# A change to a kernel

A Trainium2 kernel in raw Bass. Each change is traced through the code before it is run; then its result is given, and at the end why.

## The inputs

The reference program's inputs, by name, type and shape:

~~~text
x: float32 [32, 32, 512]
ctx_1024: float32 [32, 257, 512]
mask_1x1xSxS2_bk0: bool [1, 1, 32, 257]
L0_xattn_Wq: float32 [512, 512]
L0_xattn_bq: float32 [512]
L0_xattn_Wk: float32 [512, 512]
L0_xattn_bk: float32 [512]
L0_xattn_Wv: float32 [512, 512]
L0_xattn_bv: float32 [512]
L0_attn_u: float32 [512, 16]
L0_attn_v: float32 [512, 16]
L0_attn_decay_logit: float32 [16]
L0_attn_alpha_logit: float32 [16]
L0_attn_k_base_gate_logit: float32 []
L0_attn_k_base_kernel: float32 [4]
L0_attn_proj_w: float32 [512, 512]
L0_attn_proj_b: float32 [512]
L0_attn_norm1_w: float32 [512]
L0_attn_norm2_w: float32 [512]
L0_attn_mlp_w1: float32 [512, 2048]
L0_attn_mlp_b1: float32 [2048]
L0_attn_mlp_w2: float32 [2048, 512]
L0_attn_mlp_b2: float32 [512]
L0_ffn_Wq: float32 [512, 512]
L0_ffn_Wk: float32 [512, 512]
L0_ffn_Wv: float32 [512, 512]
L0_ffn_Wo: float32 [512, 512]
L0_ffn_g1: float32 [512]
L0_ffn_b1: float32 [512]
L0_ffn_g2: float32 [512]
L0_ffn_b2: float32 [512]
L0_ffn_Wg: float32 [512, 8]
L0_ffn_W1: float32 [8, 512, 256]
L0_ffn_W2: float32 [8, 256, 512]
L1_xattn_wq: float32 [512, 512]
L1_xattn_wk: float32 [512, 512]
L1_xattn_wv: float32 [512, 512]
L1_xattn_wo_w: float32 [512, 512]
L1_xattn_wo_b: float32 [512]
L1_attn_Wq: float32 [512, 512]
L1_attn_bq: float32 [512]
L1_attn_Wk: float32 [512, 512]
L1_attn_bk: float32 [512]
L1_attn_Wv: float32 [512, 512]
L1_attn_bv: float32 [512]
L1_attn_Wo: float32 [512, 512]
L1_attn_bo: float32 [512]
L1_attn_J_attn: float32 [16, 32, 32]
L1_attn_lambda_attn: float32 []
L1_ffn_router_w: float32 [512, 8]
L1_ffn_w1: float32 [8, 512, 512]
L1_ffn_w2: float32 [8, 512, 512]
L1_ffn_shared_gate_up: float32 [512, 1024]
L1_ffn_shared_down: float32 [512, 512]
L1_ffn_shared_gate_w: float32 [512, 1]
~~~

## The kernel

This version passes the check below. Parts that the changes do not touch are left out, as marked.

~~~python
from contextlib import ExitStack
import numpy as np
import concourse.bass as bass
from concourse import mybir
ALU = mybir.AluOpType
ACT = mybir.ActivationFunctionType
AX_X = mybir.AxisListType.X
F32 = mybir.dt.float32
F32R = mybir.dt.float32r
U8 = mybir.dt.uint8
U32 = mybir.dt.uint32
I32 = mybir.dt.int32
P = 128
D = 512
C = D // P
BATCH, SEQ = 32, 32
TOK = BATCH * SEQ
T = TOK // P
PB = P // SEQ
G = TOK // 512
TG = T // G
KEYS = 257
KT = 2
HEADS, DK = 16, 32
HG = 4
R = 16
E = 8
NW = 2
NCT, NCK = 7, 5
NC4 = 2
NVR = 2
NR = 2
NCL = (C - 1) * BATCH + P
NTMP = 4
# ... lines 35 to 40 stand in the diff
SCL = {"decay": (0, R), "alpha": (R, R), "gate": (2 * R, 1), "kern": (2 * R + 1, 4), "lam": (2 * R + 5, 1)}
NSCL = 2 * R + 6
SML = {"uv": (0, 2 * R)}
NSML = 2 * R
SPL = {"wg": (0, E), "router": (E, E + 1), "bk0": (2 * E + 1, 1)}
# ... lines 46 to 49 left out
NCON = 7 * P + E * E + PB + 1
def constants():
    con = np.zeros((P, NCON), np.float32)
    j, i = np.meshgrid(np.arange(P), np.arange(P), indexing="ij")
    same = (j // SEQ) == (i // SEQ)
# ... lines 55 to 59 left out
    con[:, 6 * P:7 * P] = np.where(k > q, -1e30, 0.0)
    e, f = np.meshgrid(np.arange(E), np.arange(E), indexing="ij")
    con[:, 7 * P:7 * P + E * E] = (f < e).astype(np.float32).reshape(1, -1)
    con[:, -1 - PB:-1] = (np.arange(P)[:, None] // SEQ) == np.arange(PB)
    con[:, -1] = np.arange(P) % SEQ
# ... lines 65 to 70 stand in the diff
    con[:, 0:P] = k < m
    con[:, P:2 * P] = 1.0
    con[:, 2 * P:2 * P + T] = P * np.arange(T)
    con[:, 2 * P + T:] = np.arange(NT)
    return con
# ... lines 76 to 91 stand in the diff
class Jobs:
    def __init__(self):
        self.ready, self.bank, self.drain, self.frees, self.last, self.hi = {}, {}, {}, {}, {}, {}
        self.at, self.count, self.owner = 0, {"act": 0, "dve": 0}, [None] * 8
    def add(self, key, drain, banks=1, unit=None, split=False, at=None):
        self.at = self.at + -self.at % banks if at is None else at
        b = self.at % 8
        before = [self.owner[x] for x in range(b, b + banks) if self.owner[x] is not None]
        need = {}
        for k in before:
            eng, n = self.drain[k]
            need[eng] = max(need.get(eng, 0), n)
        self.frees[key] = need
        for x in range(b, b + banks):
            self.owner[x] = key
        self.at = (b + banks) % 8
        self.bank[key] = b
        self.ready[key] = len(self.ready) + 1
        self.count[drain] += 1
        self.drain[key] = (drain, self.count[drain])
        if split:
            assert drain == "dve"
            self.hi[key] = len(self.hi) + 1
        if unit is not None:
            self.last[unit] = self.ready[key]
def plan():
    J = Jobs()
# ... lines 119 to 127 left out
    def features(name, eng, unit, g, split=False):
# ... lines 129 to 135 left out
    def rows(name):
# ... lines 137 to 230 left out
        if t >= 1:
            J.add(("o5", t - 1), "dve", banks=4, split=True)
    turn(lambda t: J.add(("x5", t), "dve", unit="4.o"), "t8", lambda g: features(("sg",), "act", "5.gate", g))
    rows("rrow")
    for m in range(C):
# ... lines 236 to 244 stand in the diff
            J.add(("m1", i), "act", unit=f"6.w1.{i}")
        if i + 1 < NT:
            J.add(("xt", i + 1), "dve", split=True)
        if i >= 1:
# ... lines 249 to 258 stand in the diff
            return stack.enter_context(nc.sbuf_tensor(name, shape, dt))
        def sem(name):
            return stack.enter_context(nc.semaphore(name))
        X = sb("X", [P, T, D])
        H = sb("H", [P, T, D])
        h_at = nc.sbuf_base - 4 * T * D
        pool_area = sb("pool_area", [P, 4 * 4096])
# ... lines 266 to 283 left out
        T1, B1 = (T1h, T1l), (B1h, B1l)
        W = sb("W", [P, NW, C, D])
        SCP = sb("SCP", [P, NTMP, D])
        clh = nc.alloc_sbuf_tensor_at("clh", [P, NCL], F32R, offset=nc.sbuf_base - 4 * 2 * D)
        cll = nc.alloc_sbuf_tensor_at("cll", [P, NCL], F32R, offset=nc.sbuf_base - 4 * D)
        XN = sb("XN", [P, 2, D])
        vec = sb("vec", [P, len(VEC), C])
        row = sb("row", [P, NR, D])
        scl = sb("scl", [P, NSCL])
# ... lines 293 to 298 stand in the diff
        half = sb("half", [P, R])
        bns = sb("bns", [P, 6])
        mv = sb("mv", [P, T, 2])
        ve = sb("ve", [P, T, 3])
        rs = sb("rs", [P, T, 2])
        tiny = sb("tiny", [P, 16, 64])
# ... lines 305 to 308 left out
        PL = sb("PL", [P, 2, PB])
        idx = sb("idx", [P, TOP, T], U32)
        eid = sb("eid", [1, NT], I32)
        PS = stack.enter_context(nc.psum_tensor("PS", [P, 8, 512], F32))
        def area(first, *shape):
            n = int(np.prod(shape))
            v = pool_area[:, first:first + n]
            names = " ".join("abcd"[:len(shape)])
            return v if len(shape) == 1 else v.rearrange(f"p ({names}) -> p {names}", **{k: s for k, s in zip("abcd", shape)})
        A0, A1, A2, A3 = (area(4096 * i, C, TOK) for i in range(4))
        A2t, A3t = (area(4096 * i, T, D) for i in (2, 3))
        XNf = XN[:, :, :].rearrange("p a b -> p (a b)")
# ... lines 321 to 327 stand in the diff
        dis_ = jb[:, :, :].rearrange("p a b -> p (a b)")[:, 0:NDIS]
        ident = cst[:, 0:P]
        convm = cst[:, CON["shift"][0]:CON["shift"][0] + P]
        def con_(name):
            a, n = CON[name]
            return cst[:, a:a + n]
        def d_(name):
            a, n = DIS[name]
            return dis_[:, a:a + n]
# ... lines 337 to 342 left out
            return scl[:, a:a + n]
        def bc(ap, *shape):
            return ap.to_broadcast(shape)
        ready = sem("ready")
# ... lines 347 to 353 stand in the diff
        sel_ready = sem("sel_ready")
        idx_ready = sem("idx_ready")
        eid_ready = sem("eid_ready")
# ... lines 357 to 364 stand in the diff
        w_split = sem("w_split")
        tmp_ready = sem("tmp_ready")
        high = sem("high")
        row_in = [sem(f"row_in{i}") for i in range(NR)]
# ... lines 369 to 419 left out
        tmps = {}
# ... lines 421 to 423 left out
        ring = [key for key in J.hi if key[0] == "h1"]
        silu_done = lambda i: J.drain["m1", i][1]
        y_copied = lambda i: J.drain["m2", i][1]
        def banks(key, n=1):
            b = J.bank[key]
            return PS[:, b, :] if n == 1 else PS[:, b:b + n, :]
# ... lines 430 to 452 left out
        for shape in ([(C, KEYS)] * 2 + [(KT, D)] * 2 + [(C, KT * P)] * NC4 + [(C, KEYS)] * 2 + [(KT, D)] * 2):
# ... lines 454 to 469 left out
        AT = area(2 * 4096, T, P)
        HH = A3t
        def tok(t):
            return slice(t * P, (t + 1) * P)
# ... lines 474 to 492 stand in the diff
        def low_w(u):
            s = slot(u)
            return Wl[:, s, :, :] if s < NW else W6l[:, s - NW, :, :]
        block = stack.enter_context(nc.Block())
        @block.sync
# ... lines 498 to 516 stand in the diff
                sp.dma_start(row[:, i % NR, :], rows[i:i + 1, :].to_broadcast([P, D])).then_inc(row_in[i % NR], 16)
            sp.dma_start(cst[:, :], con).then_inc(cst_in, 16)
            for t in range(T):
                sp.dma_start(X[:, t, :], x[t]).then_inc(x_in[t], 16)
            sp.dma_start(vec[:, :, :], vecs).then_inc(const_in, 16)
# ... lines 522 to 524 left out
            sp.dma_start(sml[:, :, :], small).then_inc(const_in, 16)
            sp.dma_start(sc[:, 0:NSPLW], small2).then_inc(const_in, 16)
            sp.dma_start(jb[:, :, :], jbd).then_inc(const_in, 16)
            for j in range(PB):
                sp.dma_start(mk8[j * SEQ:(j + 1) * SEQ, :], mask).then_inc(const_in, 16)
            load_row(0)
            load_row(1)
            def load_ct(i):
                if i == CT_EARLY:
                    sp.wait_ge(ready, J.ready["q", G - 1, C - 1])
# ... lines 535 to 540 left out
                sp.dma_start(CT[i % NCT], ctx_t[i]).then_inc(ctx_t_in[i % NCT], 16)
            def load_ck(i):
# ... lines 543 to 548 left out
                sp.dma_start(CK[i % NCK][:, 0:KT, :], ctx[i, 0:KT * P, :].rearrange("(k p) d -> p k d", p=P)).then_inc(ctx_in[i % NCK], 16)
            def load_cl(t):
                if t >= 2:
                    sp.wait_ge(ready, J.ready["u", t - 2])
                sp.dma_start(CL[t % 2], ctx[t * PB:(t + 1) * PB, KT * P, :]).then_inc(cl_in[t % 2], 16)
# ... lines 554 to 574 left out
            sp.wait_ge(dve_drained, J.drain["t6", T - 1][1])
            sp.wait_ge(ready, J.ready["h2", 3, G - 1, C - 1])
            sp.dma_start(ctxl, ctx_last).then_inc(last_in, 16)
            sp.wait_ge(ready, J.ready["o2", 3, T - 1, 1])
            for b in range(BATCH):
                if b >= NC4:
                    sp.wait_ge(ct_split, b - NC4 + 2)
                sp.dma_start(CT4[b % NC4], ctx_t[b, :, :, 0:KT * P]).then_inc(ctx4_in[b % NC4], 16)
                if b == 1:
                    sp.wait_ge(act_drained, J.drain["vl",][1])
# ... lines 585 to 592 left out
                if NC4 <= b < NC4 + NT:
                    sp.dma_start(xs_dram[b - NC4], Z).then_inc(zeroed, 16)
            v = BATCH - 1
            sp.wait_ge(ready, J.ready["o4", v - NVR])
            sp.dma_start(vrow[0:1, v % NVR, :], VL[v:v + 1, :]).then_inc(vrow_in[v % NVR], 16)
            for u in range(28, TILE0):
# ... lines 599 to 632 stand in the diff
        def _(pe):
            def wait_banks(key):
                for eng, n in J.frees[key].items():
                    pe.wait_ge(drained[eng], n)
            def wait_unit(name):
                u = UNIT[name]
                pe.wait_ge(w_split, u + 1)
                return high_w(u), low_w(u)
# ... lines 641 to 654 left out
            def feature_major(name, w, src, g, ms=range(C)):
                for m in ms:
                    wait_banks(name + (g, m))
                    for c in range(C):
                        mm = split_product(banks(name + (g, m)), cut(w, slice(None), c, slice(m * P, (m + 1) * P)),
                                           cut(src, slice(None), c, grp(g)), c == 0, c == C - 1)
                    mm.then_inc(ready, 1)
            def token_major(key, w, src, t, chunks=range(C)):
                wait_banks(key)
                for c in chunks:
                    mm = split_product(banks(key), cut(src, slice(None), c, tok(t)), cut(w, slice(None), c, slice(None)),
                                       c == chunks[0], c == chunks[-1])
                mm.then_inc(ready, 1)
            def turn(product, name, first=None, xn=xn):
# ... lines 669 to 672 left out
                for t in range(T - LAG, T):
                    if t == T - TAIL and first is not None:
                        wait((name, TG - 1))
                        first()
                    transpose_tile(name, t, xn, XNB[name])
                wait((name, T - 1))
# ... lines 679 to 695 left out
            def wait(key):
                pe.wait_ge(*after(key))
# ... lines 698 to 903 left out
            for b in range(BATCH + 1):
# ... lines 905 to 940 left out
                if b >= 1:
                    wait(("l4", v))
                    wait(("v4", v, 1))
# ... lines 944 to 958 left out
            wait(("o4", BATCH - 1))
            turn(lambda t: token_major(("x4", t), wo4, T1, t), "t7", lambda: feature_major(("q5",), wait_unit("4.q"), T1, 0))
            feature_major(("q5",), wait_unit("4.q"), T1, 1)
# ... lines 962 to 964 left out
            wait(("k5", G - 1, C - 1))
            for g in range(G):
                for m in range(C):
                    wait_banks(("qj", g, m))
                    nc.tensor.matmul(banks(("qj", g, m)), jb[:, m, :], A2[:, m, grp(g)], start=True, stop=True).then_inc(ready, 1)
# ... lines 970 to 972 left out
            wait(("v5", T - 1))
            wait(("qj", G - 1, C - 1))
# ... lines 975 to 981 left out
            def out5(t):
                wait(("o5", t))
                token_major(("x5", t), wo5, T1, t)
            turn(out5, "t8", lambda: feature_major(("sg",), wait_unit("5.gate"), T1, 0), lambda t: H[:, t, :])
            per_token_rows("rrow", T1, "router")
# ... lines 987 to 993 stand in the diff
            at = banks(("pos",))[:, 0:T * E]
            n_of = banks(("pos",))[:, T * E:T * E + E]
            sel = tiny[:, 5, :]
            nc.tensor.matmul(at, d_("earlier"), sel, start=True, stop=False)
            for t in range(T - 1):
                nc.tensor.matmul(at[:, (t + 1) * E:].rearrange("p (t e) -> p t e", e=E), d_("ones"),
                                 bc(sel[:, t * E:(t + 1) * E].unsqueeze(1), P, T - 1 - t, E), start=False, stop=t == T - 2)
# ... lines 1001 to 1009 stand in the diff
                    mm = nc.tensor.transpose(banks(key)[:, c * P:(c + 1) * P], src[:, c * P:(c + 1) * P], ident)
                mm.then_inc(ready, 1)
            def tile_product(key, unit, pair, i):
                w = wait_unit(unit)
# ... lines 1014 to 1018 left out
            def transpose_in(i):
                pe.wait_ge(xs_in[i % NXS], 16 * (i // NXS + 1))
                transpose_rows(("xt", i), XS[:, i % NXS, :])
            transpose_in(0)
            for i in range(NT + 1):
                if i < NT:
                    wait(("xt", i))
                    tile_product(("m1", i), f"6.w1.{i}", (XTh, XTl), i)
                if i + 1 < NT:
                    transpose_in(i + 1)
                if i >= 1:
                    wait(("mt", i - 1))
                    tile_product(("m2", i - 1), f"6.w2.{i - 1}", (HTh, HTl), i - 1)
# ... lines 1032 to 1041 stand in the diff
            def step(ins):
                own[0] += 1
                ins.then_inc(act_step, 1)
# ... lines 1045 to 1051 stand in the diff
                    act.wait_ge(ready, J.last["5.up"])
                nc.scalar.copy(high_w(u), raw(u)).then_inc(w_high, 1)
            def next_after(name):
                split_high(UNIT[name] + NW)
            def drain_features(name, dst, scale=1.0, groups=range(G)):
                for g in groups:
                    for m in range(C):
                        act.wait_ge(ready, J.ready[name + (g, m)])
                        nc.scalar.activation(dst[:, m, grp(g)], banks(name + (g, m)), ACT.Copy, scale=scale).then_inc(act_drained, 1)
            def drain_rows(name, n):
                for g in range(G):
                    act.wait_ge(ready, J.ready[name, g])
                    nc.scalar.copy(XNf[0:n, grp(g)], banks((name, g))[0:n, :]).then_inc(act_drained, 1)
            def high_transposes(name, t, high_part=T1h):
                act.wait_ge(ready, J.ready[name, t])
                nc.scalar.copy(high_part[:, :, tok(t)], banks((name, t)).rearrange("p (c n) -> p c n", c=C)).then_inc(high, 1)
            def high_scaled(name, t, dst, w, b, before):
                act.wait_ge(ready, J.ready[name, t])
                free = before if t < NTMP else (name, t - NTMP)
                if free is not None:
                    act.wait_ge(dve_drained, J.drain[free][1])
                for c in range(C):
                    step(nc.scalar.activation(SCP[:, t % NTMP, c * P:(c + 1) * P], banks((name, t))[:, c * P:(c + 1) * P], ACT.Identity,
                                              scale=w[:, c:c + 1], bias=0.0 if b is None else b[:, c:c + 1]))
                act.wait_ge(act_step, own[0])
                nc.scalar.copy(dst[:, :, tok(t)], SCP[:, t % NTMP, :].rearrange("p (c n) -> p c n", c=C)).then_inc(high, 1)
            def high_of_tmp(key, i, dst):
                act.wait_ge(tmp_ready, tmps[key])
                nc.scalar.copy(dst, SCP[:, i % NTMP, :].rearrange("p (c n) -> p c n", c=C) if len(dst.shape) == 3 else SCP[:, i % NTMP, :]).then_inc(high, 1)
            def high_after_func(name, func, bias, groups=range(G)):
                keys = [name + (g, m) for g in groups for m in range(C)]
                for i in range(len(keys) + 1):
                    if i < len(keys):
# ... lines 1085 to 1087 left out
                        if n >= NTMP:
                            act.wait_ge(dve_drained, J.drain[ring[n - NTMP]][1])
# ... lines 1090 to 1092 left out
                    if i >= 1:
# ... lines 1094 to 1096 left out
                        nc.scalar.copy(B1h[:, key[-1], grp(key[-2])], SCP[:, n % NTMP, :]).then_inc(high, 1)
                    before = mine
            def high_values(name, v):
                act.wait_ge(ready, J.ready[name, v])
                src = banks((name, v), 4)[:, :, 0:P].rearrange("p j (h q) -> p j h q", h=C)
# ... lines 1102 to 1120 left out
            for t in range(T + 1):
                if t < T:
                    act.wait_ge(bias_ready, soft["s", t])
                    nc.scalar.activation(P1[:, t % 2, :], banks(("s", t))[:, 0:KEYS], ACT.Exp, bias=tiny[:, 2 + t % 2, 0:1],
                                         scale=float(D) ** -0.5, accum_out=tiny[:, 4 + t % 2, 0:1]).then_inc(act_drained, 1)
# ... lines 1126 to 1166 left out
            for t in range(T + 1):
                if t < T:
# ... lines 1169 to 1172 left out
                    nc.scalar.activation(SCP[:, t % 2, :].rearrange("p (l n) -> p l n", l=HG), bk[:, :, 0:P], ACT.Copy,
                                         scale=float(DK) ** -0.5).then_inc(act_drained, 1)
# ... lines 1175 to 1249 left out
            def drain_tanh(n, b, dst, th, g):
                for m in range(C):
                    act.wait_ge(ready, J.ready[n, g, m])
                    step(nc.scalar.activation(dst[:, m, grp(g)], banks((n, g, m)), ACT.Identity, bias=v_(b)[:, m:m + 1]))
                    nc.scalar.activation(th[:, m, grp(g)], banks((n, g, m)), ACT.Tanh, bias=v_(b)[:, m:m + 1]).then_inc(act_drained, 1)
# ... lines 1255 to 1262 left out
            act.wait_ge(zeroed, 16 * NT)
# ... lines 1264 to 1267 left out
            for g in range(G):
                for m in range(C):
                    act.wait_ge(ready, J.ready["qj", g, m])
                    nc.scalar.activation(QJ[:, m, grp(g)], banks(("qj", g, m)), ACT.Copy, scale=tiny[:, 11, 0:1]).then_inc(act_drained, 1)
            next_after("4.v")
            for t in range(T + 1):
                if t < T:
                    act.wait_ge(bias_ready, soft["s5", t])
                    nc.scalar.activation(SCP[:, t % 2, :], SCP[:, t % 2, :], ACT.Exp).then_inc(exp_ready, 1)
# ... lines 1277 to 1280 left out
            def gate_silu(g, ms=range(C)):
                for m in ms:
                    act.wait_ge(ready, J.ready["sg", g, m])
                    nc.scalar.activation(A2[:, m, grp(g)], banks(("sg", g, m)), ACT.Silu).then_inc(act_drained, 1)
            gate_silu(0)
            for t in range(T - TAIL, T):
# ... lines 1287 to 1317 stand in the diff
        @block.gpsimd
        def _(pool):
            def power(name, n=1):
                for t in range(T):
                    pool.wait_ge(base_ready, powers[name, t])
                    nc.gpsimd.tensor_tensor(rs[:, t, 0:n], ve[:, t, 0:n], half[:, 0:n], ALU.pow).then_inc(power_ready, 1)
            def add_row(name, dst, reader, first):
                i = ROW.index(name)
                pool.wait_ge(row_in[i % NR], 16 * (i // NR + 1))
                for t in range(T):
                    pool.wait_ge(reader, first + t + 1)
                    nc.gpsimd.tensor_tensor(dst[:, t, :], dst[:, t, :], r_(name), ALU.add).then_inc(bias_added, 1)
# ... lines 1330 to 1348 left out
            pool.wait_ge(zeroed, 16 * NT)
            pool.wait_ge(idx_ready, 1)
            rows_in = xs_dram.rearrange("i p d -> (i p) d")
            for t in range(T):
# ... lines 1353 to 1366 stand in the diff
            def link(ins):
                steps[0] += 1
                ins.then_inc(dve_step, 1)
                dve.wait_ge(dve_step, steps[0])
# ... lines 1371 to 1387 left out
            def norm(name, job, src, t):
# ... lines 1389 to 1391 left out
                xt = XN[:, t % 2, :]
                if name == "n8":
                    nc.vector.tensor_scalar(H[:, t, :], X[:, t, :], mv[:, t, 0:1], rs[:, t, 0:1],
                                            ALU.subtract, ALU.mult).then_inc(xn_ready, 1)
                elif name == "n3":
                    nc.vector.tensor_scalar(xt, H[:, t, :], rs[:, t, 0:1], None, ALU.mult).then_inc(xn_ready, 1)
                elif name == "n2":
                    link(nc.vector.tensor_scalar(H[:, t, :], X[:, t, :], mv[:, t, 0:1], rs[:, t, 0:1], ALU.subtract, ALU.mult))
                    nc.vector.tensor_scalar(HH[:, t, :], H[:, t, :], rs[:, t, 1:2], None, ALU.mult).then_inc(qk_scaled, 1)
                elif name == "n4":
                    link(nc.vector.tensor_scalar(H[:, t, :], X[:, t, :], mv[:, t, 0:1], rs[:, t, 0:1], ALU.subtract, ALU.mult))
                    nc.vector.tensor_scalar(xt, H[:, t, :], rs[:, t, 1:2], None, ALU.mult).then_inc(xn_ready, 1)
                else:
                    nc.vector.tensor_scalar(xt, src[:, t, :], mv[:, t, 0:1], rs[:, t, 0:1],
                                            ALU.subtract, ALU.mult).then_inc(xn_ready, 1)
            def turn(drain_product, name, job, src, drain_tile, first=None):
                for t in range(T):
# ... lines 1409 to 1411 left out
                    dve.wait_ge(dve_drained, J.drain[done][1])
# ... lines 1413 to 1423 left out
            def split_low(u):
                if u >= len(UNITS):
                    return
                dve.wait_ge(w_high, u + 1)
                nc.vector.tensor_tensor(low_w(u), raw(u), high_w(u).bitcast(F32), ALU.subtract).then_inc(w_split, 1)
            def next_after(name):
                split_low(UNIT[name] + NW)
            def low(key, pair, at, src=None, bias=None):
                dve.wait_ge(high, J.hi[key])
                hi, lo = pair[0][at], pair[1][at]
                src = banks(key) if src is None else src
                if len(hi.shape) == 3:
                    src = src.rearrange("p (c n) -> p c n", c=C)
# ... lines 1437 to 1448 left out
            def low_values(name, v):
                dve.wait_ge(high, J.hi[name, v])
                src = banks((name, v), 4)[:, :, 0:P].rearrange("p j (h q) -> p j h q", h=C)
# ... lines 1452 to 1499 left out
            link(nc.vector.tensor_scalar(dec[:, 2, :], dec[:, 1, :], con_("pos"), None, ALU.mult))
# ... lines 1501 to 1627 left out
            def route(name, cols, renorm):
# ... lines 1629 to 1632 left out
                src = banks((name,))[:, 0:T * cols].rearrange("p (t e) -> p t e", e=cols)
# ... lines 1634 to 1646 left out
                link(nc.vector.tensor_tensor(rank_in[:, 1, :, :], rank_in[:, 1, :, :], bc(con_("before").unsqueeze(1), P, T, E * E), ALU.mult))
# ... lines 1648 to 1662 left out
            def weighted(key, t, e):
                dve.wait_ge(ready, J.ready[key])
                nc.vector.scalar_tensor_tensor(X[:, t, :], banks(key), cw[:, t, e:e + 1], X[:, t, :],
                                               ALU.mult, ALU.add).then_inc(dve_drained, 1)
# ... lines 1667 to 1702 left out
            for b in range(BATCH):
# ... lines 1704 to 1706 left out
                for k in range(KT):
                    dve.wait_ge(ready, J.ready["v4", b, k])
                    nc.vector.tensor_copy(Vb[b % 2][:, k, :], banks(("v4", b, k))).then_inc(dve_drained, 1)
# ... lines 1710 to 1712 left out
                nc.vector.tensor_tensor(S, banks(("s4", b), 4)[:, :, 0:KEYS], bc(mk[:, :].unsqueeze(1), P, C, KEYS), ALU.mult).then_inc(dve_drained, 1)
                dve.wait_ge(dve_drained, J.drain["s4", b][1])
# ... lines 1715 to 1721 left out
                nc.vector.tensor_tensor(S, S, bc(tiny[:, 1, 8:8 + C].unsqueeze(2), P, C, KEYS), ALU.mult).then_inc(prob_ready, 1)
# ... lines 1723 to 1727 left out
            turn(out4_drain, "n7", "t7", X, lambda t: low_transposes("t7", t))
# ... lines 1729 to 1732 left out
            for t in range(T):
                dve.wait_ge(ready, J.ready["v5", t])
                nc.vector.tensor_tensor(A2t[:, t, :], banks(("v5", t)), bias, ALU.add).then_inc(dve_drained, 1)
            next_after("4.v")
            for t in range(T):
                dve.wait_ge(ready, J.ready["s5", t])
                bk = banks(("s5", t), 4)
                nc.vector.scalar_tensor_tensor(SCP[:, t % 2, :].rearrange("p (l n) -> p l n", l=HG), bk[:, :, 0:P], float(DK) ** -0.5,
                                               bc(con_("causal").unsqueeze(1), P, HG, P), ALU.mult, ALU.add).then_inc(dve_drained, 1)
                dve.wait_ge(dve_drained, J.drain["s5", t][1])
# ... lines 1743 to 1750 left out
            turn(out5_drain, "n8", "t8", X, lambda t: low_transposes("t8", t))
            next_after("4.o")
            route("r6", E + 1, False)
            te = lambda row: tiny[:, row, :].rearrange("p (t e) -> p t e", e=E)
# ... lines 1755 to 1761 stand in the diff
            n_of = banks(("pos",))[:, T * E:T * E + E]
            link(nc.vector.tensor_tensor(over, bc(n_of.unsqueeze(2), P, E, T), bc(d_("full").unsqueeze(1), P, E, T), ALU.is_gt))
            link(nc.vector.reduce_sum(tiles, over, AX_X))
            link(nc.vector.tensor_tensor(over, bc(tiles.unsqueeze(1), P, E, E),
                                         con_("before").rearrange("p (e f) -> p e f", f=E), ALU.mult))
            link(nc.vector.reduce_sum(first_tile, over, AX_X))
            nc.vector.scalar_tensor_tensor(place, bc(first_tile.unsqueeze(1), P, T, E), float(P), at,
                                           ALU.mult, ALU.add).then_inc(dve_drained, 1)
            dve.wait_ge(dve_drained, J.drain["pos",][1])
            link(nc.vector.scalar_tensor_tensor(place, place, 1.0, sel, ALU.add, ALU.mult))
            step(nc.vector.reduce_max(last_slot, place, AX_X))
            link(nc.vector.reduce_sum(both, place, AX_X))
            step(nc.vector.tensor_tensor(first_slot, both, last_slot, ALU.subtract))
# ... lines 1775 to 1793 stand in the diff
                    dve.wait_ge(act_drained, J.drain["sg", g, m][1])
                    dve.wait_ge(ready, J.ready["su", g, m])
                    nc.vector.tensor_tensor(SCP[:, i % NTMP, :], banks(("su", g, m)), A2[:, m, grp(g)], ALU.mult).then_inc(tmp_ready, 1)
                    if i:
# ... lines 1798 to 1808 stand in the diff
                if i >= 1:
                    split_low(TILE0 + 2 * i + 3)
# ... lines 1811 to 1824 stand in the diff
    A = {k: np.asarray(v) for k, v in inp.items()}
    def unit(w):
        return w.reshape(C, P, D).transpose(1, 0, 2)
    mats = [A["L0_xattn_Wq"].T, A["L0_xattn_Wk"], A["L0_xattn_Wv"].T, A["L0_attn_proj_w"].T]
# ... lines 1829 to 1839 left out
    units = np.ascontiguousarray(np.stack([unit(m) for m in mats]))
# ... lines 1841 to 1843 left out
    vecs = np.ascontiguousarray(np.stack(vs).reshape(len(VEC), C, P).transpose(2, 0, 1))
    rows = np.stack([A["L0_xattn_bv"], A["L0_attn_proj_b"], A["L0_attn_mlp_b2"], A["L1_xattn_wo_b"], A["L1_attn_bv"], A["L1_attn_bo"]])
# ... lines 1846 to 1850 left out
    small = np.ascontiguousarray(sm.reshape(C, P, NSML).transpose(1, 0, 2))
    jbd = np.zeros((P, C, P), np.float32)
# ... lines 1853 to 1855 left out
    ctx = A["ctx_1024"]
    arrays = {
        "x_dram": np.ascontiguousarray(A["x"].reshape(T, P, D)),
        "ctx_dram": np.ascontiguousarray(ctx),
        "ctx_t_dram": np.pad(ctx.transpose(0, 2, 1).reshape(BATCH, C, P, KEYS).transpose(0, 2, 1, 3), ((0, 0), (0, 0), (0, 0), (0, 1))),
        "ctx_last_dram": np.ascontiguousarray(ctx[:, KEYS - 1, :].reshape(BATCH, C, P).transpose(2, 1, 0)),
        "mask_dram": np.ascontiguousarray(A["mask_1x1xSxS2_bk0"].reshape(SEQ, KEYS)),
# ... lines 1863 to 1873 stand in the diff
    return r.results[0]["out_dram"].reshape(BATCH, SEQ, D)
~~~

## The check

Each version is built for the chip and then run in the instruction-level simulator with its race detector on. The run must end, and the outputs must be finite and agree with the reference within bounds. A version can fail by a data race, a semaphore race, a deadlock, NaN or inf, wrong values, a read of memory that it has not written, or a refusal by the build. The simulator fills memory that was never written with NaN and refuses most reads of bytes that still belong to an earlier tile.

## Change 1, to the kernel above

~~~diff
--- before.py
+++ after.py
@@ -35,6 +35,7 @@
 TOP = 2
 NT = (TOK * TOP + E * (P - 1)) // P
 NW6 = 4
+NRAW = 5
 NXS, NHS, NYS = 3, 2, 3
 VEC = ["bq0", "norm1", "norm2", "mb10", "mb11", "mb12", "mb13", "g1", "b1", "g2", "b2", "bq5", "bk5"]
 ROW = ["bv0", "proj_b", "mb2", "wo_b", "bv5", "bo5"]
@@ -65,6 +66,13 @@
     return con
 DIS = {"earlier": (0, P), "ones": (P, P), "full": (2 * P, T), "tile": (2 * P + T, NT)}
 NDIS = 2 * P + T + NT
+def dispatch_rows():
+    con = np.zeros((P, TOP * T + NT, 2), np.uint32)
+    for k in range(TOP):
+        for t in range(T):
+            con[:, k * T + t, 0] = k * TOK + t * P + np.arange(P)
+    con[:, TOP * T:, 0] = TOP * TOK + np.arange(P)[:, None] + P * np.arange(NT)
+    return con.reshape(P, -1)
 def dispatch_constants():
     con = np.zeros((P, NDIS), np.float32)
     k, m = np.meshgrid(np.arange(P), np.arange(P), indexing="ij")
@@ -76,16 +84,15 @@
 UNITS = (["0.wq", "0.wk", "0.wv", "1.proj"] + [f"1.w{i}.{b}" for b in range(4) for i in (1, 2)]
          + ["2.q", "2.k", "2.v", "2.o"] + [f"2.w{i}.{b}" for b in range(4) for i in (1, 2)]
          + ["3.q", "3.k", "3.v", "3.o", "4.q", "4.k", "4.v", "4.o"]
-         + ["5.gate", "5.up"])
+         + ["5.gate", "5.up", "5.down"])
 TILE0 = len(UNITS)
 def tile_order():
     order = [("w1", 0)]
     for i in range(1, NT):
         order += [("w1", i), ("w2", i - 1)]
     return order + [("w2", NT - 1)]
-UNITS += [f"6.{w}.{i}" for w, i in tile_order()] + ["5.down"]
-DOWN_ROW = TILE0
-EXPERT_ROW = TILE0 + 1
+UNITS += [f"6.{w}.{i}" for w, i in tile_order()] + ["5.down.again"]
+EXPERT_ROW = TILE0
 UNIT = {name: i for i, name in enumerate(UNITS)}
 LAG = 3
 TAIL = 2
@@ -236,9 +243,12 @@
         J.add(("sg", 1, m), "act", unit="5.gate")
         if m == 0:
             J.add(("r6",), "dve")
-    J.add(("pos",), "dve")
+        if m == 2:
+            J.add(("pos",), "dve")
     for g in range(G):
         features(("su",), "dve", "5.up", g, True)
+    for t in range(TG):
+        J.add(("os", t), "dve", unit="5.down")
     J.add(("xt", 0), "dve", split=True)
     for i in range(NT + 1):
         if i < NT:
@@ -249,10 +259,10 @@
             J.add(("m2", i - 1), "act", unit=f"6.w2.{i - 1}")
         if i < NT:
             J.add(("mt", i), "dve", split=True)
-    for t in range(T):
-        J.add(("os", t), "dve", unit="5.down")
+    for t in range(TG, T):
+        J.add(("os", t), "dve", unit="5.down.again")
     return J
-def build(nc, x, ctx, ctx_t, ctx_last, mask, units, vecs, rows, scalars, small, small2, jbd, con, dis, xs_dram, ys_dram, out):
+def build(nc, x, ctx, ctx_t, ctx_last, mask, units, vecs, rows, scalars, small, small2, jbd, con, dis, meta, xs_dram, yt_dram, meta_dram, out):
     J = plan()
     with ExitStack() as stack:
         def sb(name, shape, dt=F32):
@@ -293,6 +303,11 @@
         sml = sb("sml", [P, C, NSML])
         cst = sb("cst", [P, NCON])
         jb = sb("jb", [P, C, P])
+        rest_at = nc.sbuf_base - 4 * C * P + 4 * (NDIS + -NDIS % 8)
+        idx2 = nc.alloc_sbuf_tensor_at("idx2", [P, TOP, T], U32, offset=rest_at)
+        whose = nc.alloc_sbuf_tensor_at("whose", [P, TOP, T, 2], U32, offset=rest_at + 4 * TOP * T)
+        of_slot = nc.alloc_sbuf_tensor_at("of_slot", [P, NT, 2], U32, offset=rest_at + 4 * 3 * TOP * T)
+        assert NDIS + 8 + 3 * TOP * T + 2 * NT <= C * P
         mk8 = sb("mk8", [P, KEYS], U8)
         mk = sb("mk", [P, KEYS])
         nm = sb("nm", [P, KEYS])
@@ -321,7 +336,8 @@
         Hf = H[:, :, :].rearrange("p a b -> p (a b)")
         QJ = Hf.rearrange("p (c t) -> p c t", c=C)
         rank_in = area(3 * 4096, 2, T, E * E)
-        W6 = area(2 * 4096, NW6 - NW, C, D)
+        W6 = area(2 * 4096, 2, C, D)
+        W6s = SCP[:, :, :]
         XS = A3t[:, 0:NXS, :]
         HS = A3t[:, NXS:NXS + NHS, :]
         YS = A3t[:, NXS + NHS:NXS + NHS + NYS, :]
@@ -347,7 +363,15 @@
         act_drained = sem("act_drained")
         dve_drained = sem("dve_drained")
         drained = {"act": act_drained, "dve": dve_drained}
-        w_full = [sem(f"w_full{i}") for i in range(NW6)]
+        w_full = [sem(f"w_full{i}") for i in range(NRAW)]
+        whose_in = sem("whose_in")
+        whose_ready = sem("whose_ready")
+        meta_in = sem("meta_in")
+        meta_zeroed = sem("meta_zeroed")
+        meta_scattered = sem("meta_scattered")
+        of_slot_in = sem("of_slot_in")
+        y_in = [sem(f"y_in{i}") for i in range(T // 2)]
+        x_done = sem("x_done")
         zero_made = sem("zero_made")
         zeroed = sem("zeroed")
         dis_in = sem("dis_in")
@@ -357,8 +381,6 @@
         scattered = sem("scattered")
         xs_in = [sem(f"xs_in{i}") for i in range(NXS)]
         ys_out = [sem(f"ys_out{i}") for i in range(NYS)]
-        gathered = [sem(f"gathered{i}") for i in range(T)]
-        gather_used = sem("gather_used")
         small_high = sem("small_high")
         small_split = sem("small_split")
         w_high = sem("w_high")
@@ -474,19 +496,18 @@
         def grp(g):
             return slice(g * 512, (g + 1) * 512)
         def slot(u):
-            return u % NW if u < TILE0 else (u - TILE0) % NW6
+            return u % NW if u < TILE0 else (u - TILE0 + 1) % NW6
+        def raw_slot(u):
+            return u % NW if u < TILE0 else (u - TILE0 + 1) % NRAW
+        def earlier(u, place):
+            return max((v for v in range(u) if place(v) == place(u)), default=None)
         def fills(u):
-            if u < TILE0:
-                return u // NW + 1
-            k = u - TILE0
-            return k // NW6 + 1 + (TILE0 // NW if k % NW6 < NW else 0)
+            return sum(raw_slot(v) == raw_slot(u) for v in range(u + 1))
         def before_in_slot(u):
-            if u < TILE0 + NW:
-                return u - NW if u >= NW else None
-            return u - NW6 if u >= TILE0 + NW6 else None
+            return earlier(u, slot)
         def raw(u):
-            s = slot(u)
-            return W[:, s, :, :] if s < NW else W6[:, s - NW, :, :]
+            s = raw_slot(u)
+            return W[:, s, :, :] if s < NW else W6[:, s - NW, :, :] if s < NRAW - 1 else W6s
         def high_w(u):
             s = slot(u)
             return Wh[:, s, :, :] if s < NW else W6h[:, s - NW, :, :]
@@ -498,19 +519,19 @@
         def _(sp):
             experts = units[EXPERT_ROW:EXPERT_ROW + 2 * E].rearrange("(e w) p c d -> e w p c d", w=2)
             def load_unit(u):
-                if before_in_slot(u) is not None:
-                    sp.wait_ge(w_split, before_in_slot(u) + 1)
+                if earlier(u, raw_slot) is not None:
+                    sp.wait_ge(w_split, earlier(u, raw_slot) + 1)
                 elif u >= TILE0:
-                    sp.wait_ge(tmp_ready, tmps["su", G - 1, C - 1])
+                    sp.wait_ge(dve_drained, J.drain["su", G - 1, C - 1][1])
                 if u < TILE0:
                     src = units[u]
-                elif UNITS[u] == "5.down":
-                    src = units[DOWN_ROW]
+                elif UNITS[u] == "5.down.again":
+                    src = units[UNIT["5.down"]]
                 else:
                     _, w, i = UNITS[u].split(".")
                     e = sp.value_load(eid[0:1, int(i):int(i) + 1], min_val=0, max_val=E - 1)
                     src = experts[bass.ds(e, 1), int(w[1]) - 1].rearrange("e p c d -> (e p) c d")
-                sp.dma_start(raw(u), src).then_inc(w_full[slot(u)], 16)
+                sp.dma_start(raw(u), src).then_inc(w_full[raw_slot(u)], 16)
             def load_row(i, before=None):
                 if before is not None:
                     sp.wait_ge(bias_added, added[before, T - 1])
@@ -599,34 +620,25 @@
                 load_unit(u)
                 if u == 29:
                     load_row(5, "wo_b")
-            sp.wait_ge(ready, J.ready["qj", G - 1, C - 1])
-            sp.dma_start(dis_, dis).then_inc(dis_in, 16)
-            def load_tile(i):
-                if i < NT:
-                    if i >= NXS:
-                        sp.wait_ge(ready, J.ready["xt", i - NXS])
-                    sp.dma_start(XS[:, i % NXS, :], xs_dram[i]).then_inc(xs_in[i % NXS], 16)
-            def store_tile(i):
-                sp.wait_ge(act_drained, y_copied(i))
-                sp.dma_start(ys_dram[i], YS[:, i % NYS, :]).then_inc(ys_out[i % NYS], 16)
+                if u == TILE0 - 2:
+                    sp.wait_ge(ready, J.ready["qj", G - 1, C - 1])
+                    sp.dma_start(dis_, dis).then_inc(dis_in, 16)
+                    sp.dma_start(whose[:, :, :, :], meta[:, 0:TOP * T * 2].rearrange("p (k t n) -> p k t n", k=TOP, n=2)).then_inc(whose_in, 16)
+                    sp.dma_start(of_slot[:, :, :], meta[:, TOP * T * 2:].rearrange("p (i n) -> p i n", n=2)).then_inc(meta_in, 16)
+                    sp.wait_ge(meta_in, 16)
+                    sp.dma_start(meta_dram.rearrange("p (i n) -> p i n", n=2), of_slot[:, :, :]).then_inc(meta_zeroed, 16)
             sp.wait_ge(eid_ready, 1)
-            for k in range(NW6):
-                load_unit(TILE0 + k)
-            sp.wait_ge(scattered, 16 * TOP * T)
-            for i in range(NXS):
-                load_tile(i)
-            for k in range(NW6, 2 * NW6):
-                load_unit(TILE0 + k)
-            for i in range(NT + 1):
-                if i >= 1:
-                    load_tile(i + NXS - 1)
-                    if TILE0 + 2 * i + 7 < len(UNITS):
-                        load_unit(TILE0 + 2 * i + 7)
-                    store_tile(i - 1)
-                if TILE0 + 2 * i + 8 < len(UNITS):
-                    load_unit(TILE0 + 2 * i + 8)
-            for t in range(T):
-                sp.wait_ge(dve_drained, J.drain["os", t][1])
+            for u in range(TILE0, len(UNITS)):
+                load_unit(u)
+            for n in range(NYS):
+                sp.wait_ge(ys_out[n], 16 * len(range(n, NT, NYS)))
+            sp.wait_ge(w_split, len(UNITS))
+            for t in range(0, T, 2):
+                for k, dst in enumerate((H, A2t)):
+                    src = yt_dram[k * TOK + t * P:k * TOK + (t + 2) * P, :].rearrange("(t p) d -> p t d", p=P)
+                    sp.dma_start(dst[:, t:t + 2, :], src).then_inc(y_in[t // 2], 16)
+            for t in range(T):
+                sp.wait_ge(x_done, TOP * (t + 1))
                 sp.dma_start(out[t], X[:, t, :]).then_inc(stored, 16)
             sp.wait_ge(stored, 16 * T)
         @block.tensor
@@ -987,7 +999,7 @@
             w = wait_unit("5.gate")
             feature_major(("sg",), w, T1, 1, [0])
             per_token("r6", "rrow", E + 1)
-            feature_major(("sg",), w, T1, 1, range(1, C))
+            feature_major(("sg",), w, T1, 1, [1, 2])
             pe.wait_ge(sel_ready, 1)
             pe.wait_ge(dis_in, 16)
             wait_banks(("pos",))
@@ -1001,9 +1013,16 @@
             for t in range(T):
                 mm = nc.tensor.matmul(n_of, d_("ones"), sel[:, t * E:(t + 1) * E], start=t == 0, stop=t == T - 1)
             mm.then_inc(ready, 1)
+            feature_major(("sg",), w, T1, 1, [3])
             w = wait_unit("5.up")
             for g in range(G):
                 feature_major(("su",), w, T1, g)
+            def shared_out(unit, tokens):
+                w = wait_unit(unit)
+                for t in tokens:
+                    wait(("su", t // TG, C - 1))
+                    token_major(("os", t), w, B1, t)
+            shared_out("5.down", range(TG))
             def transpose_rows(key, src):
                 wait_banks(key)
                 for c in range(C):
@@ -1032,10 +1051,7 @@
                 if i < NT:
                     wait(("m1", i))
                     transpose_rows(("mt", i), HS[:, i % NHS, :])
-            w = wait_unit("5.down")
-            for t in range(T):
-                wait(("su", t // TG, C - 1))
-                token_major(("os", t), w, B1, t)
+            shared_out("5.down.again", range(TG, T))
         @block.scalar
         def _(act):
             own = [0]
@@ -1045,7 +1061,7 @@
             def split_high(u):
                 if u >= len(UNITS):
                     return
-                act.wait_ge(w_full[slot(u)], 16 * fills(u))
+                act.wait_ge(w_full[raw_slot(u)], 16 * fills(u))
                 if before_in_slot(u) is not None:
                     act.wait_ge(ready, J.last[UNITS[before_in_slot(u)]])
                 elif u >= TILE0:
@@ -1287,31 +1303,46 @@
                 high_transposes("t8", t)
             next_after("4.o")
             drain_rows("rrow", E + 1)
-            gate_silu(1)
+            gate_silu(1, [0])
             act.wait_ge(bias_ready, soft["r6"])
             nc.scalar.activation(tiny[:, 6, :], tiny[:, 6, :], ACT.Exp).then_inc(exp_ready, 1)
             nc.scalar.activation(tiny[:, 12, 0:T], tiny[:, 12, 0:T], ACT.Exp, scale=-1.0).then_inc(exp_ready, 1)
+            gate_silu(1, range(1, C))
+            next_after("5.gate")
             for g in range(G):
                 for m in range(C):
                     high_of_tmp(("su", g, m), g * C + m, B1h[:, m, grp(g)])
-            for k in range(NW6):
+            def load_tile(i):
+                if i < NT:
+                    nc.scalar.dma_start(XS[:, i % NXS, :], xs_dram[i]).then_inc(xs_in[i % NXS], 16)
+            act.wait_ge(scattered, 16 * TOP * T)
+            for i in range(NXS):
+                load_tile(i)
+            for k in range(2):
                 split_high(TILE0 + k)
             def high_tile(key, dst, i):
                 act.wait_ge(ready, J.ready[key])
                 nc.scalar.copy(dst[:, i % 2, :], banks(key)).then_inc(high, 1)
             high_tile(("xt", 0), XTh, 0)
+            load_tile(NXS)
+            for k in range(2, NW6):
+                split_high(TILE0 + k)
             for i in range(NT + 1):
                 if i < NT:
                     act.wait_ge(ready, J.ready["m1", i])
                     nc.scalar.activation(HS[:, i % NHS, :], banks(("m1", i)), ACT.Silu).then_inc(act_drained, 1)
                 if i + 1 < NT:
                     high_tile(("xt", i + 1), XTh, i + 1)
+                    load_tile(i + 1 + NXS)
                 if i >= 1:
                     split_high(TILE0 + 2 * i + 3)
                     act.wait_ge(ready, J.ready["m2", i - 1])
                     if i - 1 >= NYS:
                         act.wait_ge(ys_out[(i - 1) % NYS], 16 * ((i - 1) // NYS))
-                    nc.scalar.copy(YS[:, (i - 1) % NYS, :], banks(("m2", i - 1))).then_inc(act_drained, 1)
+                    elif i == 1:
+                        act.wait_ge(of_slot_in, 16)
+                    nc.scalar.activation(YS[:, (i - 1) % NYS, :], banks(("m2", i - 1)), ACT.Copy,
+                                         scale=of_slot[:, i - 1, 1:2].bitcast(F32)).then_inc(act_drained, 1)
                 if i < NT:
                     high_tile(("mt", i), HTh, i)
                     split_high(TILE0 + 2 * i + 4)
@@ -1353,14 +1384,20 @@
                 for k in range(TOP):
                     nc.gpsimd.indirect_dma_start(rows_in, bass.IndirectOffsetOnAxis(idx[:, k, t:t + 1], 0),
                                                  H[:, t, :], None).then_inc(scattered, 16)
-            rows_out = ys_dram.rearrange("i p d -> (i p) d")
-            for n in range(NYS):
-                pool.wait_ge(ys_out[n], 16 * len(range(n, NT, NYS)))
-            for n in range(TOP * T):
-                if n >= T:
-                    pool.wait_ge(gather_used, n - T + 1)
-                nc.gpsimd.indirect_dma_start(H[:, n % T, :], None, rows_out,
-                                             bass.IndirectOffsetOnAxis(idx[:, n % TOP, n // TOP:n // TOP + 1], 0)).then_inc(gathered[n % T], 16)
+            slots = meta_dram.rearrange("p (i n) -> (p i) n", n=2)
+            pool.wait_ge(meta_zeroed, 16)
+            pool.wait_ge(whose_ready, 1)
+            for t in range(T):
+                for k in range(TOP):
+                    nc.gpsimd.indirect_dma_start(slots, bass.IndirectOffsetOnAxis(idx2[:, k, t:t + 1], 0),
+                                                 whose[:, k, t, :], None).then_inc(meta_scattered, 16)
+            pool.wait_ge(meta_scattered, 16 * TOP * T)
+            nc.gpsimd.dma_start(of_slot[:, :, :], meta_dram.rearrange("p (i n) -> p i n", n=2)).then_inc(of_slot_in, 16)
+            pool.wait_ge(of_slot_in, 16)
+            for i in range(NT):
+                pool.wait_ge(act_drained, y_copied(i))
+                nc.gpsimd.indirect_dma_start(yt_dram, bass.IndirectOffsetOnAxis(of_slot[:, i, 0:1], 0),
+                                             YS[:, i % NYS, :], None).then_inc(ys_out[i % NYS], 16)
         @block.vector
         def _(dve):
             steps = [0]
@@ -1755,7 +1792,7 @@
             sel, place, over, one = te(5), te(2), te(3), te(7)
             tiles, first_tile, end_tile = (tiny[:, 4, i * E:(i + 1) * E] for i in range(3))
             last_slot, both, first_slot = (tiny[:, 8, i * T:(i + 1) * T] for i in range(3))
-            slot_w = [tiny[:, 9, k * T:(k + 1) * T] for k in range(TOP)]
+            part_of, cell = tiny[:, 9, 0:TOP * T], tiny[:, 10, 0:TOP * T]
             dve.wait_ge(dis_in, 16)
             dve.wait_ge(ready, J.ready["pos",])
             at = banks(("pos",))[:, 0:T * E].rearrange("p (t e) -> p t e", e=E)
@@ -1775,19 +1812,31 @@
             step(nc.vector.tensor_scalar(idx[:, 1, :], last_slot, 1.0, None, ALU.subtract))
             fence()
             nc.vector.tensor_scalar(idx[:, 0, :], first_slot, 1.0, None, ALU.subtract).then_inc(idx_ready, 1)
+            dve.wait_ge(idx_ready, 1)
             link(nc.vector.tensor_tensor(end_tile, tiles, first_tile, ALU.add))
             past = rank_in[0:1, 1, :, :].rearrange("p t n -> p (t n)")[:, 0:NT * E].rearrange("p (i e) -> p i e", e=E)
             link(nc.vector.tensor_tensor(past, bc(d_("tile")[0:1].unsqueeze(2), 1, NT, E), bc(end_tile[0:1].unsqueeze(1), 1, NT, E), ALU.is_ge))
             e_of = rank_in[0:1, 0, 0, 0:NT]
             link(nc.vector.reduce_sum(e_of, past, AX_X))
             nc.vector.tensor_scalar(eid[:, :], e_of, float(E - 1), None, ALU.min).then_inc(eid_ready, 1)
+            dve.wait_ge(whose_in, 16)
             for k, at_ in enumerate((first_slot, last_slot)):
                 link(nc.vector.tensor_tensor(one, place, bc(at_.unsqueeze(2), P, T, E), ALU.is_equal))
                 link(nc.vector.tensor_tensor(one, one, cw[:, :, 0:E], ALU.mult))
-                link(nc.vector.reduce_sum(slot_w[k], one, AX_X))
+                link(nc.vector.reduce_sum(whose[:, k, :, 1].bitcast(F32), one, AX_X))
+            ix = idx[:, :, :].rearrange("p k t -> p (k t)")
+            link(nc.vector.tensor_scalar(part_of, ix, 1.0 / P, None, ALU.mult))
+            reached = pool_area[:, 3 * 4096:3 * 4096 + TOP * T * NT].rearrange("p (s i) -> p s i", i=NT)
+            link(nc.vector.tensor_tensor(reached, bc(part_of.unsqueeze(2), P, TOP * T, NT),
+                                         bc(d_("tile").unsqueeze(1), P, TOP * T, NT), ALU.is_ge))
+            link(nc.vector.reduce_sum(cell, reached, AX_X))
+            link(nc.vector.tensor_scalar(cell, cell, 1.0, float(1 - NT * P), ALU.subtract, ALU.mult))
+            nc.vector.scalar_tensor_tensor(idx2[:, :, :].rearrange("p k t -> p (k t)"), ix, float(NT), cell,
+                                           ALU.mult, ALU.add).then_inc(whose_ready, 1)
             dve.wait_ge(exp_ready, exps["sig"])
             link(nc.vector.tensor_scalar(tiny[:, 12, 0:T], tiny[:, 12, 0:T], 1.0, None, ALU.add))
             link(nc.vector.reciprocal(cw[:, :, E], tiny[:, 12, 0:T]))
+            next_after("5.gate")
             for g in range(G):
                 for m in range(C):
                     i = g * C + m
@@ -1798,11 +1847,17 @@
                         gp, mp = divmod(i - 1, C)
                         low_tmp(("su", gp, mp), B1, (A_, mp, grp(gp)), i - 1)
             low_tmp(("su", G - 1, C - 1), B1, (A_, C - 1, grp(G - 1)), G * C - 1)
-            for k in range(NW6):
-                split_low(TILE0 + k)
             def low_tile(key, pair, i):
                 low(key, pair, (A_, i % 2, A_))
+            split_low(TILE0)
+            for t in range(2):
+                weighted(("os", t), t, E)
+            split_low(TILE0 + 1)
+            for t in range(2, TG):
+                weighted(("os", t), t, E)
             low_tile(("xt", 0), (XTh, XTl), 0)
+            for k in range(2, NW6):
+                split_low(TILE0 + k)
             for i in range(NT + 1):
                 if i + 1 < NT:
                     low_tile(("xt", i + 1), (XTh, XTl), i + 1)
@@ -1811,14 +1866,16 @@
                 if i < NT:
                     low_tile(("mt", i), (HTh, HTl), i)
                     split_low(TILE0 + 2 * i + 4)
-            for t in range(T):
-                for k in range(TOP):
-                    n = TOP * t + k
-                    dve.wait_ge(gathered[n % T], 16 * (n // T + 1))
-                    nc.vector.scalar_tensor_tensor(X[:, t, :], H[:, n % T, :], slot_w[k][:, t:t + 1], X[:, t, :],
-                                                   ALU.mult, ALU.add).then_inc(gather_used, 1)
-                    dve.wait_ge(gather_used, n + 1)
+            for t in range(TG, T):
                 weighted(("os", t), t, E)
+            for t in range(T):
+                dve.wait_ge(y_in[t // 2], 16 * TOP)
+                for k, src in enumerate((H, A2t)):
+                    if k:
+                        dve.wait_ge(x_done, TOP * t + k)
+                    elif t == 0:
+                        dve.wait_ge(dve_drained, J.drain["os", T - 1][1])
+                    nc.vector.tensor_tensor(X[:, t, :], X[:, t, :], src[:, t, :], ALU.add).then_inc(x_done, 1)
 def kernel(**inp):
     import concourse.bacc as _bacc
     from concourse.bass_utils import run_bass_kernel_spmd as _run
@@ -1863,11 +1920,12 @@
         "units_dram": units, "vecs_dram": vecs, "rows_dram": rows, "scalars_dram": scalars, "small_dram": small,
         "small_split_dram": np.pad(spl, ((0, 0), (0, NSPLW - C * NSPL))),
         "jbd_dram": jbd, "con_dram": constants(),
-        "dis_dram": dispatch_constants(),
+        "dis_dram": dispatch_constants(), "meta_in_dram": dispatch_rows(),
     }
     nc = _bacc.Bacc("TRN2", target_bir_lowering=False, num_devices=1)
     args = [nc.dram_tensor(k, v.shape, mybir.dt.from_np(v.dtype), kind="ExternalInput").ap() for k, v in arrays.items()]
-    args += [nc.dram_tensor(k, (NT, P, D), F32, kind="Internal").ap() for k in ("xs_dram", "ys_dram")]
+    for name, shape, dt in (("xs_dram", (NT, P, D), F32), ("yt_dram", (TOP * TOK + NT * P, D), F32), ("meta_dram", (P, NT * 2), U32)):
+        args.append(nc.dram_tensor(name, shape, dt, kind="Internal").ap())
     args.append(nc.dram_tensor("out_dram", (T, P, D), F32, kind="ExternalOutput").ap())
     build(nc, *args)
     r = _run(nc, [arrays], core_ids=[0])
~~~

### Trace

1. Hunks, in order.
- `NRAW = 5` and `dispatch_rows` are added: uint32 [128, 78].
- `5.down` becomes unit 34, so `TILE0 = 35`; `5.down.again` ends the list; `EXPERT_ROW = 35`.
- The plan moves `pos` between `sg 1,2` and `sg 1,3`, and `os 0..3` before `xt 0`.
- `idx2`, `whose` and `of_slot` are placed inside `jb`.
- A fifth raw weight buffer `W6s` lies over `SCP`.
- New semaphores appear; `gathered` and `gather_used` go.
- `slot`, `raw_slot`, `fills` and `before_in_slot` are rewritten.
- SP loses tile loads and stores, and gains metadata DMAs and final `yt_dram` loads.
- PE, ACT, Pool and DVE follow: ACT loads tiles and scales YS, Pool scatters YS rows, DVE adds two tiles per token tile.

2. Units. The counts 4+8+4+8+8+3 give 35. NT = (2048+1016)//128 = 23, so there are 46 tile units, 35..80, and `5.down.again` is 81. Before the change the shared matrix had row 34 and the experts began at 35, so `units[UNIT["5.down"]]` and `EXPERT_ROW` still name the same rows.

3. Does the weight ring overwrite a live buffer? For k = u-35, the high/low slot is (k+1)%4 and the raw slot (k+1)%5. k=0: high slot 1, earlier unit 33, so ACT waits for `J.last["5.up"]`. k=1,2: slots 2,3, no earlier unit, the `elif` wait on `5.up`. k=3: slot 0, earlier unit 34, wait on `os 3`. A middle trip, k=6 at i=1: the earlier user is k=2 (w2.0), and ACT has just waited for `m2 0`. Last, k=46 at i=21: earlier user k=42 (w2.20), waited for in that trip. At i=22, k=47 is unit 82 and returns. Each wait names an earlier PE job.

4. Raw loads: k=0 goes to raw 1 after `w_split` 34; k=1,2 go to W6, which is A2; k=3 to SCP; k=4 to raw 0 after `w_split` 35. A2 and SCP are read by the `su` work. The first loads there wait for `J.drain["su", G - 1, C - 1][1]` on `dve_drained`, stricter than the old `tmp_ready`; the last low part on DVE follows every `high_of_tmp` read, since low waits on `high`. `fills` counts raw slots and `w_full` is indexed by `raw_slot` on both sides. One load per raw slot is in flight, so no wait counts a stranger's increments.

5. Plan against PE order: `sg 1,0`, `r6`, `sg 1,1..2`, `pos`, `sg 1,3`, `su`, `os 0..3`, `xt 0`, tiles, `os 4..7`. PE issues the same. DVE drains `r6`, `pos`, `su`, `os 0..3`, `xt 0`, ..., `os 4..7`: the same. ACT's order of `sg`, `m1`, `m2` holds as well.

6. Could the new interleaving stop? ACT drains `sg 1,0`, does both Exp instructions, then drains 1..3. PE at `pos` needs `sel_ready`, which rests on `r6`, and that is not behind `sg 1,3`. `next_after("5.gate")` on ACT waits for `sg 1,3`, after `pos`; DVE does `split_low(34)` after its pos work and before `su`. Unit 34's load waits for `w_split` 33 (unit 32). SP's `qj` wait sits after loading 33; `qj` precedes `next_after("4.v")` on ACT, so unit 32's split does not depend on 34. For tiles, DVE's `split_low(35)` needs ACT past `scattered`, which Pool reaches from `idx_ready`, set earlier. No cycle.

7. Does the jb region hold? NDIS = 256+8+23 = 287, rounded to 288. Then 16 + 32 + 46 words end at 382 of 512. The DMAs into it follow the `qj` wait. DVE writes `idx2` and `whose` after `whose_in`, which carries that wait. `of_slot` is loaded, stored to `meta_dram` after `meta_in`, then rewritten by Pool after `meta_zeroed` and 16*16 of `meta_scattered`. Each step has its semaphore; two DMAs on a queue are not ordered by it, as the Trainium skill's DMA page says, and nothing here relies on that.

8. Index arithmetic. Slot s = 128*i + p must become row p*23 + i of `meta_dram`. `part_of` = s/128 is exact; the `is_ge` sum against 0..22 gives i+1; `cell` = i*(1-2944); `s*23 + cell` = 128*23*i + 23p + i - 2944*i = 23p + i. The largest product is near 67,700, below 2^24, so fp32 is exact. Slots are unique, as the DMA page demands within one scatter. Column 1 receives the weight for the same k; unreached slots keep weight 0 and a private row 2048 + p + 128*i in a 4992-row `yt_dram`. All 2048 token rows get written, so the final reads find data.

9. `reached` lies at the start of A3: 368 words, over `e_of` and under `XS`. `e_of` is read by the `eid` instruction earlier on the in-order DVE, with linked instructions between. Can ACT's first `load_tile` overwrite `reached`, now that SP's `eid_ready` wait no longer precedes it? `scattered` alone would not order that, because the scatter starts at `idx_ready`. But ACT first runs `high_of_tmp` for all eight `su` keys, each waiting on `tmp_ready`, and DVE increments that only after the linked `reduce_sum(cell, reached, AX_X)`. Ordered.

10. XS reuse: `load_tile(3)` follows `high_tile(("xt", 0)...)`, which waited for PE's transpose of tile 0; in the loop `load_tile(i+4)` follows the wait for `xt i+1`, the same slot mod 3. Last, i+4 = 23 is skipped.

11. YS: ACT waits for `of_slot_in` at i=1 and for `ys_out` from tile 3 on; Pool scatters after `y_copied(i)`. `scale=of_slot[:, i - 1, 1:2].bitcast(F32)` is a [128,1] pointer with Copy, the form already used for QJ. SWDGE posts 16 per DMA, matching the counts 8, 8, 7.

12. The tail. SP waits for all `ys_out` and `w_split` 82 before writing H and A2t. A2t's last users are raw weights, covered by `w_split`; H's scatter reads finished before ACT's tile loads, upstream of `ys_out`. `y_in[t//2]` gets two DMAs and is waited for at 32, the full sum. X: `os 7` is awaited at t=0, k=1 waits for `x_done` 2t+1, and stores wait for 2(t+1). `tiny` row 10 may have users in omitted lines; none printed is live there.

13. Forecast: no fault survives. The riskiest new access is ACT's unguarded-looking first XS load over `reached`, closed by `act.wait_ge(tmp_ready, tmps[key])`; next is the load into SCP, closed by the `su` drain wait. What remains is omitted aliasing and builder checks on uint32 operands.

Verdict before the run: it passes the check (chance of passing: 80 in 100).

### Result

The version passed the check. It also gave the right result on a Trainium2 chip.

## Why change 1 passed

A near version failed with a data race:

~~~text
RaceCondition: Single-core race (core 0)
WRITE(yt_dram) without proper synchronization with prior op WRITE(yt_dram) that updates ys_out1 to 48, but this WRITE only waited on ys_out1 >= 32. Both are SDMA packets (numbered per (queue, engine) ring, over the whole run, in the order their producers registered them): prior is packet #40 on SWDGE queue 0 (qPoolDynamic) engine 12; current is packet #42 on SWDGE queue 0 (qPoolDynamic) engine 12: same ring (engine 12), but no packet from #40 up to (not including) #42 carries DMB or WB, and a bit on the later packet itself orders nothing before it. Remedy: DMB or WB on the earlier packet (or o [cut]
[cut]
~~~

From that version to this one:

~~~diff
--- before.py
+++ after.py
@@ -72,5 +72,5 @@
         for t in range(T):
             con[:, k * T + t, 0] = k * TOK + t * P + np.arange(P)
-    con[:, TOP * T:, 0] = (TOP * TOK + np.arange(P))[:, None]
+    con[:, TOP * T:, 0] = TOP * TOK + np.arange(P)[:, None] + P * np.arange(NT)
     return con.reshape(P, -1)
 def dispatch_constants():
@@ -1837,4 +1837,5 @@
             link(nc.vector.tensor_scalar(tiny[:, 12, 0:T], tiny[:, 12, 0:T], 1.0, None, ALU.add))
             link(nc.vector.reciprocal(cw[:, :, E], tiny[:, 12, 0:T]))
+            next_after("5.gate")
             for g in range(G):
                 for m in range(C):
@@ -1924,5 +1925,5 @@
     nc = _bacc.Bacc("TRN2", target_bir_lowering=False, num_devices=1)
     args = [nc.dram_tensor(k, v.shape, mybir.dt.from_np(v.dtype), kind="ExternalInput").ap() for k, v in arrays.items()]
-    for name, shape, dt in (("xs_dram", (NT, P, D), F32), ("yt_dram", (TOP * TOK + P, D), F32), ("meta_dram", (P, NT * 2), U32)):
+    for name, shape, dt in (("xs_dram", (NT, P, D), F32), ("yt_dram", (TOP * TOK + NT * P, D), F32), ("meta_dram", (P, NT * 2), U32)):
         args.append(nc.dram_tensor(name, shape, dt, kind="Internal").ap())
     args.append(nc.dram_tensor("out_dram", (T, P, D), F32, kind="ExternalOutput").ap())
~~~

The easiest place to break is the scatter of the 23 YS tiles. Pool issues `indirect_dma_start(yt_dram, ...)` for tile i after `y_copied(i)` alone. The only wait on an earlier scatter is ACT's `ys_out` wait for the tile three before, which guards the reuse of the YS slot. Neighbouring scatters are therefore unordered at `yt_dram`, so their rows must differ.

Token rows are distinct, one per pair of k and token. Unfilled slots keep their preset row, and `TOP * TOK + np.arange(P)[:, None] + P * np.arange(NT)` makes it 2048 + p + 128*i, one per slot, in a buffer of 2048 + 2944 = 4992 rows.

In the near version the preset was `(TOP * TOK + np.arange(P))[:, None]`, and `yt_dram` had `TOP * TOK + P` rows. Unfilled slots of one partition in two tiles then shared row 2048 + p. The message shows it: the prior write raises `ys_out1` to 48, the third use of slot 1, so tile 7; the later write had waited only for 32. The later tile is not named, likely 8 or 9. The deciding rule is the DMA page's: sharing a queue does not order two DMAs that write the same bytes, and here the second write had not waited for the first's full completion semaphore. The message agrees. Final loads read rows 0 to 2047 only; no chip run of the near version is shown. The hunk that adds `next_after("5.gate")` on DVE is a separate repair: without it `split_low(34)` is never issued and `w_split` ends one short of the 82 that SP awaits. It does not touch `yt_dram` or the waits on `ys_out`.

The trace in hindsight. The forecast was right. Step 8 decided it: unreached slots get "a private row 2048 + p + 128*i in a 4992-row `yt_dram`", which the near version lacks. The trace stated this but did not use it: its remark on uniqueness within one scatter is about the slots written to `meta_dram`. It never asked whether the YS scatters of different tiles are ordered at `yt_dram`; step 11 checked the scale operand, YS reuse and the counts only. Step 4's claim about the last low part and step 12's about `tiny` row 10 lean on left-out lines. The pass settles the build's acceptance of the uint32 operands and shows that the checker found no race over SCP; the chip run gave right values.

To carry over. When a loop issues indirect scatters to one DRAM buffer and waits only for its source slot, check that rows are unique across all scatters in flight, the rows of unfilled slots included.
